# A change to a kernel

A Trainium2 kernel in raw Bass. Each change is traced through the code before it is run; then its result is given, and at the end why.

## The kernel

This version passes the check below. Parts that the changes do not touch are left out, as marked.

~~~python
import numpy as np
import concourse.bass as bass
from concourse import mybir
from contextlib import ExitStack
fp32 = mybir.dt.float32
fp32r = mybir.dt.float32r
int32 = mybir.dt.int32
uint32 = mybir.dt.uint32
ALU = mybir.AluOpType
ACT = mybir.ActivationFunctionType
AX = mybir.AxisListType
def gated_block_kernel(nc, x, ctx, g_xattn, g_ffn, wq, bq, wk, bk, wv, bv, gqw, gkw, wo, bo,
                       Wq, Bq, Wk, Bk, Wv, Bv, Wo, Bo, router_w, router_b, W1, b1, W2, b2,
                       ln1_g, ln1_b, ln2_g, ln2_b, out):
    B, S, D = x.shape
    H = 16
    DH = D // H
    E, _, F = W1.shape
    P = 128
    TT = S // P
    KD = D // P
    NT = B * TT
    NTOK = B * S
    NF = F // P
    EPS = 1e-5
    SCALE = DH ** -0.5
    G = 4
    HG = H // G
    SLOT = 256
    SA = SLOT // P
    MAXS = NTOK // SLOT + E - 1
    COLS = (MAXS + 1) * SA
    PAD = 2 * NTOK
    qk_dram = nc.dram_tensor("qk_dram", (4, 2, P, S), fp32, kind="Internal").ap()
    m_dram = nc.dram_tensor("m_dram", (2, 32, 4, 32), fp32, kind="Internal").ap()
    x1_dram = nc.dram_tensor("x1_dram", (NTOK, D), fp32, kind="Internal").ap()
    res_dram = nc.dram_tensor("res_dram", (NTOK, D), fp32, kind="Internal").ap()
    xf_dram = nc.dram_tensor("xf_dram", (NTOK, D), fp32, kind="Internal").ap()
    es = ExitStack()
    with es:
        def sb(name, shape, dt=fp32):
            return es.enter_context(nc.sbuf_tensor(name, shape, dt))
        def psum(name, shape):
            return es.enter_context(nc.psum_tensor(name, shape, fp32))
        def sem(name):
            return es.enter_context(nc.semaphore(name))
# ... lines 47 to 49 left out
        rows_bc = sb("rows_bc", [P, 9, D])
        BO, BO2, BV, G1, B1, RW, G2, B2, GRW = range(9)
# ... lines 52 to 60 left out
        t_r = sb("t_r", [P, TT, D])
# ... lines 62 to 75 left out
        mv = [sb(f"mv{l}", [P, TT, 2]) for l in range(3)]
        var_eps = sb("var_eps", [P, TT])
        rstd = [sb(f"rstd{l}", [P, TT]) for l in range(3)]
        rg = sb("rg", [P, TT])
        kb = sb("kb", [P, TT])
        dots, means, rstds = sb("dots", [P, NT]), sb("means", [P, NT]), sb("rstds", [P, NT])
        keys = sb("keys", [P, NT])
        b2_bc = sb("b2_bc", [P, E, D])
        with ExitStack() as attention:
            def att(name, shape, dt=fp32):
                return attention.enter_context(nc.sbuf_tensor(name, shape, dt))
            W1_sb = att("W1_sb", [P, E * KD, F])
            xc = att("xc", [P, 2 * TT, D])
            xcT = att("xcT", [P, 2 * KD, S])
            oC = att("oC", [P, 2 * KD, S])
# ... lines 91 to 95 left out
            HL = att("HL", [P, 4, 2, S], fp32r)
            QS = att("QS", [P, H // 2, S], fp32r)
            KS = att("KS", [P, H // 2, S], fp32r)
# ... lines 99 to 114 left out
        slot_xT = sb("slot_xT", [P, 2, KD, SLOT], fp32r)
        W2_hi = [sb(f"W2_hi{e}", [P, NF, D], fp32r) for e in range(E)]
        before = sb("before", [P, P])
# ... lines 118 to 121 left out
        lo_is, hi_is = sb("lo_is", [P, P]), sb("hi_is", [P, COLS])
        token_id = sb("token_id", [P, NT])
        slot_x = sb("slot_x", [P, SA, D])
        slot_z = sb("slot_z", [P, SA, D])
        slot_xb = sb("slot_xb", [P, SA, D])
        slot_x1 = sb("slot_x1", [P, SA, D])
        hi_hot = sb("hi_hot", [P, 2, NT, COLS], fp32r)
        hi_f = sb("hi_f", [P, NT])
        ids, load_ids = sb("ids", [P, COLS], int32), sb("load_ids", [P, COLS], int32)
        ids_now, load_now, load_next_ids = sb("ids_now", [P, SA], int32), sb("load_now", [P, SA], int32), sb("load_next_ids", [P, SA], int32)
        r_int, r_int2 = sb("r_int", [P, NT], int32), sb("r_int2", [P, NT], int32)
        r_f = sb("r_f", [P, NT])
        onehot, upto, place = sb("onehot", [P, E, NT]), sb("upto", [P, E, NT]), sb("place", [P, E, NT])
# ... lines 135 to 141 left out
        sc, side = [[psum(f"{n}{i}", [P, 512]) for i in range(2)] for n in ("sc", "side")]
        pv = psum("pv", [P, 512])
        SEMS = {}
        def sems(names):
            return [SEMS.setdefault(n, sem(n)) for n in names.split()]
        x_loaded, c_loaded, w_loaded, W_loaded, gates_loaded = sems("x_loaded c_loaded w_loaded W_loaded gates_loaded")
        pool_ready, stack_ready, v1_ready, consts_ready, gates_ready = sems("pool_ready stack_ready v1_ready consts_ready gates_ready")
        bn_done, ve_done = sems("bn_done ve_done")
        mv_done, rstd_done = sems("mv_done0 mv_done1 mv_done2"), sems("rstd_done0 rstd_done1 rstd_done2")
# ... lines 151 to 159 left out
        r_done, dot_done, xn_done, xfm_done, xf_done, keys_ready = sems("r_done dot_done xn_done xfm_done xf_done keys_ready")
        w2_loaded, route_step, onehot_done, counts_full, ends_ready, tok_id = sems(
            "w2_loaded route_step onehot_done counts_full ends_ready tok_id")
        slot_x_loaded, slot_x1_loaded, slot_ids, slot_free, xb_ready, slot_out, out_stored, slot_T, slot_xh, slot_xT_done = sems(
            "slot_x_loaded slot_x1_loaded slot_ids slot_free xb_ready slot_out out_stored slot_T slot_xh slot_xT_done")
        hot_done, ids_full, ids_ready = sems("hot_done ids_full ids_ready")
        hid_full, hid_done, hid_split, slot_mv, slot_ve, slot_rstd, z_step, y_full, y_free, w_high, w_split_dve, x0_ready, w_early, xg1_done, x1b_done, early_split, xf_last, ids0_ready = sems(
            "hid_full hid_done hid_split slot_mv slot_ve slot_rstd z_step y_full y_free w_high w_split_dve x0_ready w_early xg1_done x1b_done early_split xf_last ids0_ready")
        av_v = av[:, :].rearrange("p (n d) -> p n d", d=32)
        pool_passed, dve_passed = sems("pool_passed dve_passed")
        W_LOADS, W_LOADS2 = 2 + 5 + 8 + 1 + 4, 3 + 16
        CONSTS = 12
        POOL_CONSTS = 6
        EARLY_LOADS, W2_LOADS = KD + 2 * 2, (E - 1) * KD + 2 * (E - 2) + 2
        TOK_CONSTS = 6
        def pair_of(g, hh):
            return 2 * g + hh // 2, hh % 2
        def maximum_of(m):
            return m // 16, m // 8 % 2, m // 2 % 4, 1 - m % 2
        def rows_of(c, n):
            return slice(64 * c, 64 * c + n)
        UNITS = 16 * G
        AHEAD = 24
        PV_AFTER = 5
        BLOCKS = {-92: ("cT", 0, 0), -90: ("cT", 1, 0), -89: ("xT", 0, 0), -88: ("xT", 1, 0), -82: ("gv", 0, 0),
# ... lines 185 to 188 left out
        EVICT = {-91: ("cT", 0), -89: ("cT", 1), -88: ("xT", 0), -87: ("xT", 1), -49: ("sT", 0), -48: ("sT", 1),
                 -44: ("q", 0), -41: ("q", 1), -39: ("k", 0), -36: ("k", 1)}
        VECTOR = {-103: (("x", 0),), -101: (("x", 1),), -100: (("x", 2),), -98: (("x", 3), ("x", TT)),
# ... lines 192 to 198 left out
        QUEUE = {-117: ("load", 0), -42: ("store", 0), -39: ("store", 1), -37: ("store", 2), -34: ("store", 3),
                 -31: ("stack", 0), -22: ("stack", 1), -10: ("stack", 2), 2: ("stack", 3)}
        QUEUE.update({16 * g - 8: ("maxima", g) for g in range(G)})
        GPSIMD = {-98: "ln0", -90: "bias", -59: "ln1", -53: "x1", -47: "residual", 80: "ln2", 113: "xf"}
        GPSIMD.update({16 * g + 20: ("an", g) for g in range(G)})
        FIRST_LAYERS = {14 + 14 * i: i for i in range(E * KD)}
        EARLY = [(w, part) for w in (0, 1, 3) for part in range(2)]
        SPLITS = {202 + 4 * i: i for i in range(2 * 3)}
        SECOND_LAYERS = {144 + 10 * i: i for i in range(2 * E)}
        BEGIN = -54
        END = B * UNITS
        OVER = 7
        FIRST_PART = [("cT", 0), ("cT", 1), ("xT", 0), ("xT", 1), ("gv", 0), ("Q", 0), ("V", 0), ("Q", 1), ("V", 1), ("Y", 0), ("Y", 1)]
        LEAD = FIRST_PART + [("sT", 0), ("sT", 1), ("q", 0), ("q", 1), ("k", 0), ("k", 1), ("v", 0), ("v", 1)]
        def at(table, u):
            return [(b, table[u - b * UNITS]) for b in range(B) if u - b * UNITS in table and (b > 0 or u >= -8)]
        def side_bank(task, i):
            return 1 if task in ("gv", "V") else 0 if task == "Q" else i % 2
        def wait(eng, s, value):
            if isinstance(value, int) and value <= 0:
                return
            eng.wait_ge(s, value)
        def release(task, n, b):
            return {"xT": (xT_done, b * 2 + n + 1), "cT": (cT_done, b * 2 + n + 1), "gv": (g4_done, b + 1),
                    "Q": (t1_done, b * 2 + n + 1), "V": (o_done, b * 2 + n + 1), "Y": (x1_done, b * 2 + n + 1),
                    "sT": (sT_done, b * 2 + n + 1), "q": (lo_done, b * 4 + n + 1), "k": (lo_done, b * 4 + n + 3),
                    "v": (v_done, b * 2 + n + 1), "O": (r_done, b * 2 + n + 1)}[task]
        def sp_program(sp):
            def load_weight(n, ap, s):
                sp.dma_start(w_sb[n][:, :, :], ap.rearrange("(k p) n -> p k n", p=P)).then_inc(s, 16)
            def load_batch(b):
                wait(sp, x1_stored, b * 16)
                wait(sp, src_done, b * TT)
                sp.dma_start(xin[:, :, :], x[b, :, :].rearrange("(t p) d -> p t d", p=P)).then_inc(x_loaded, 16)
                wait(sp, cT_full, b * 2)
                sp.dma_start(cin[:, :, :], ctx[b, :, :].rearrange("(t p) d -> p t d", p=P)).then_inc(c_loaded, 16)
            def store_qk(b, j):
                if j == 0:
                    for g in range(G):
                        wait(sp, stack_loaded[g], b * 192)
                sp.wait_ge(lo_done, b * 4 + j + 1)
                sp.dma_start(qk_dram[j, :, :, :].rearrange("h p n -> p h n"), HL[:, j, :, :].bitcast(fp32)).then_inc(qk_stored[j], 16)
# ... lines 241 to 254 left out
            def move_maxima(b, g):
                sp.wait_ge(mT_done, b * G + g + 1)
                sp.dma_start(m_dram[g % 2, :, :, :].rearrange("y a i -> a y i"), mT[:, g % 2, :]).then_inc(m_stored, 16)
                sp.wait_ge(m_stored, b * 16 * G + 16 * (g + 1))
                for c in range(2):
                    sp.dma_start(QS[64 * c + 48:64 * c + 50, 2 * g:2 * g + 2, :].bitcast(fp32),
                                 m_dram[g % 2, :, :, :].rearrange("(h u c k) a i -> c h u (k a i)", h=2, u=2, c=2)[c]).then_inc(m_loaded[g % 2], 16)
# ... lines 262 to 291 left out
            def load_first(e, k):
                sp.dma_start(W1_sb[:, e * KD + k, :], W1[e, k * P:(k + 1) * P, :]).then_inc(w_early if e < 1 else w2_loaded, 16)
            def load_second(e, half):
                if e == 0 and half == 0:
                    for s, v in ((x1_stored, B * 16), (src_done, B * TT), (cT_full, B * 2), (t1_done, B * 2), (csum_done, B * 2),
                                 (Q_full, B * 2), (V_full, B * 2), (Y_full, B * 2)):
                        sp.wait_ge(s, v)
                    sp.dma_start(b1_col[:, :], b1.rearrange("e (f p) -> p (e f)", p=P), allow_slow_non_contiguous=True).then_inc(w2_loaded, 16)
                    sp.dma_start(b2_bc[:, :, :], b2.partition_broadcast(P)).then_inc(w2_loaded, 16)
                n = NF // 2
                sp.dma_start(W2_sb[e][:, half * n:(half + 1) * n, :], W2[e, half * n * P:(half + 1) * n * P, :].rearrange("(k p) d -> p k d", p=P)).then_inc(w_early if e < 2 else w2_loaded, 16)
            for u in range(BEGIN, END):
                for b, (what, i) in at(QUEUE, u):
                    if what == "load" and b > 1:
                        load_batch(b)
# ... lines 307 to 311 left out
                    elif what == "maxima":
                        move_maxima(b, i)
                if u in FIRST_LAYERS:
                    load_first(FIRST_LAYERS[u] // KD, FIRST_LAYERS[u] % KD)
                if u in SECOND_LAYERS:
                    load_second(SECOND_LAYERS[u] // 2, SECOND_LAYERS[u] % 2)
            sp.wait_ge(xf_done, B * TT)
            sp.dma_start(xf_dram[(B - 1) * S:B * S, :].rearrange("(t p) d -> p t d", p=P), t_r[:, :, :]).then_inc(xf_last, 16)
        def pool_program(pool):
            nc.gpsimd.memset(ident[:, :], 0.0).then_inc(pool_ready, 1)
            nc.gpsimd.memset(mhalf[:, :], -0.5).then_inc(pool_ready, 1)
            pool.wait_ge(pool_ready, 2)
            nc.gpsimd.affine_select(out=ident[:, :], in_=ident[:, :], compare_op=ALU.not_equal, fill=1.0,
                                    base=0, pattern=[[-1, P]], channel_multiplier=1).then_inc(pool_ready, 1)
            steps = [0]
            def rsqrt(b, l):
                steps[0] += 1
                pool.wait_ge(mv_done[l], b * TT + TT)
                nc.gpsimd.tensor_scalar(var_eps[:, :], mv[l][:, :, 1], EPS, None, ALU.add).then_inc(ve_done, 1)
                pool.wait_ge(ve_done, steps[0])
                nc.gpsimd.tensor_tensor(rstd[l][:, :], var_eps[:, :], mhalf[:, :], ALU.pow).then_inc(rstd_done[l], 1)
                pool.wait_ge(rstd_done[l], b + 1)
            def token_rows(dram, b):
                return dram[b * S:(b + 1) * S, :].rearrange("(t p) d -> p t d", p=P)
            def scale(b):
                rsqrt(b, 0)
                nc.gpsimd.tensor_tensor(rg[:, :], rstd[0][:, :], gqw_col[:, :], ALU.mult).then_inc(rg_done, 1)
            def bias(b):
                pool.wait_ge(xg_done, b * TT + TT)
                if b == 0:
                    pool.wait_ge(consts_ready, CONSTS)
                for t in range(TT):
                    nc.gpsimd.tensor_tensor(xin[:, t, :], xin[:, t, :], rows_bc[:, BO, :], ALU.add).then_inc(xb_done, 1)
            def src_scale(b):
                rsqrt(b, 1)
            def store_x1(b):
                for t in range(TT):
                    pool.wait_ge(src_done, b * TT + t + 1)
                    nc.gpsimd.tensor_tensor(xin[:, t, :], xin[:, t, :], rows_bc[:, B2, :], ALU.add).then_inc(x1b_done, 1)
                pool.wait_ge(x1b_done, b * TT + TT)
                pool.dma_start(token_rows(x1_dram, b), xin[:, :, :]).then_inc(x1_stored, 16)
            def residual(b):
                pool.wait_ge(sT_full, b * 2 + 2)
                for t in range(TT):
                    nc.gpsimd.tensor_tensor(t_a[:, t, :], t_a[:, t, :], rows_bc[:, BO2, :], ALU.add).then_inc(res_done, 1)
                pool.wait_ge(res_done, b * TT + TT)
                pool.dma_start(token_rows(res_dram, b), t_a[:, :, :]).then_inc(res_stored, 16)
                if b == 0:
                    load_residual(0)
            def load_residual(b):
                pool.wait_ge(res_stored, b * 16 + 16)
                pool.dma_start(t_r[:, :, :], token_rows(res_dram, b)).then_inc(r_loaded, 16)
            def ffn_scale(b):
                rsqrt(b, 2)
                nc.gpsimd.tensor_copy(rstds[:, b * TT:(b + 1) * TT], rstd[2][:, :]).then_inc(keys_ready, 1)
            def ffn_input(b):
                for t in range(TT):
                    pool.wait_ge(xn_done, b * TT + t + 1)
                    nc.gpsimd.tensor_tensor(t_r[:, t, :], t_r[:, t, :], rows_bc[:, G1, :], ALU.mult).then_inc(xfm_done, 1)
                for t in range(TT):
                    pool.wait_ge(xfm_done, b * TT + t + 1)
                    nc.gpsimd.tensor_tensor(t_r[:, t, :], t_r[:, t, :], rows_bc[:, B1, :], ALU.add).then_inc(xf_done, 1)
                pool.wait_ge(xf_done, b * TT + TT)
                pool.dma_start(token_rows(xf_dram, b), t_r[:, :, :]).then_inc(xf_stored, 16)
                if b < B - 1:
                    pool.wait_ge(xf_stored, b * 16 + 16)
                    load_residual(b + 1)
            nc.gpsimd.memset(KS[:, :, :].bitcast(fp32), 1.0).then_inc(stack_ready, 1)
            pool.wait_ge(stack_ready, 1)
            pool.wait_ge(gates_loaded, 48)
# ... lines 382 to 387 left out
            def split_early(w, part):
                n = (KD, NF)[w % 2] // 2
                whole, high, low = [t[:, part * n:(part + 1) * n, :] for t in expert_weights(w)]
                if (w, part) == EARLY[0][:2]:
                    pool.wait_ge(w_early, EARLY_LOADS * 16)
                    pool.wait_ge(pv_done, (B - 1) * 16)
                    for j in range(4):
                        pool.wait_ge(qk_stored[j], B * 16)
                nc.gpsimd.tensor_copy(high, whole).then_inc(early_split, 1)
                pool.wait_ge(early_split, 2 * EARLY.index((w, part)) + 1)
                nc.gpsimd.tensor_tensor(low, whole, high.bitcast(fp32), ALU.subtract).then_inc(early_split, 1)
            def routing_constants():
                pool.wait_ge(sc_full, END)
                for t, pattern, base_id, per_row in ((thresholds, [[SLOT, NTOK // SLOT]], 0, 0), (lo_is, [[1, P]], 0, 0),
                                                     (hi_is, [[P, COLS]], 0, 0), (token_id, [[P, NT]], -PAD, 1), (expert_id, [[1, E]], 0, 0)):
                    nc.gpsimd.iota(t[:, :], pattern, base=base_id, channel_multiplier=per_row, allow_small_or_imprecise_dtypes=True).then_inc(tok_id, 1)
                nc.gpsimd.memset(ones[:, :], 1.0).then_inc(pool_ready, 1)
                nc.gpsimd.memset(before[:, :], 0.0).then_inc(pool_ready, 1)
                nc.gpsimd.memset(not_first[:, :, :], 1.0).then_inc(pool_ready, 1)
                pool.wait_ge(pool_ready, POOL_CONSTS)
                nc.gpsimd.memset(not_first[:, :, 0], 0.0).then_inc(pool_ready, 1)
                nc.gpsimd.affine_select(out=before[:, :], in_=before[:, :], compare_op=ALU.is_gt, fill=-1.0,
                                        base=0, pattern=[[1, P]], channel_multiplier=-1).then_inc(tok_id, 1)
            def normalised(b, g):
                pool.wait_ge(rec_done, b * G + g + 1)
                wait(pool, aT_done, b * 2 + g // 2)
                nc.gpsimd.tensor_tensor(an[:, :, g % 2, :], av_v[:, :, 0:DH], rec[:, :].unsqueeze(2).broadcast_to([P, S // 32, DH]), ALU.mult).then_inc(an_done, 1)
            for u in range(BEGIN, END + OVER):
# ... lines 416 to 426 left out
                    elif what == "residual":
                        residual(b)
                    elif what == "ln2":
                        ffn_scale(b)
                    elif what == "xf":
                        ffn_input(b)
                if u in SPLITS:
                    split_early(*EARLY[SPLITS[u]])
            routing_constants()
            ffn_scale(B - 1)
            tail_pool(pool)
        def act_program(act):
            act.wait_ge(gates_loaded, 48)
            nc.scalar.activation(tg[:, :], gates[:, :], ACT.Tanh).then_inc(gates_ready, 1)
            def side_work(task, i, b):
                bank = side[side_bank(task, i)]
                if task == "xT":
                    act.wait_ge(xT_full, b * 2 + i + 1)
                    nc.scalar.activation(xT[:, i, :], bank[:, :], ACT.Identity, accum_out=xsum[:, i:i + 1]).then_inc(xT_done, 1)
                elif task == "cT":
                    act.wait_ge(cT_full, b * 2 + i + 1)
                    nc.scalar.activation(cT[:, i, :], bank[:, :], ACT.Identity).then_inc(cT_done, 1)
                elif task == "sT":
                    act.wait_ge(sT_full, b * 2 + i + 1)
                    nc.scalar.activation(srcT[:, i, :], bank[:, :], ACT.Identity).then_inc(sT_done, 1)
                elif task in "qk":
                    j = i + 2 * (task == "k")
                    act.wait_ge(qk_full, b * 4 + j + 1)
                    wait(act, qk_stored[j], b * 16)
                    nc.scalar.activation(HL[:, j, 0, :], bank[:, :], ACT.Identity, bias=cols[:, 3 + j // 2, i:i + 1]).then_inc(hi_done, 1)
            def probabilities(u):
                n, c = u // 2, u % 2
                act.wait_ge(sc_full, u + 1)
                if c == 0:
                    wait(act, pv_done, (n - 8) // 2 + 1)
                nc.scalar.activation(probs[:, n % 8, c * 512:(c + 1) * 512], sc[c][:, :], ACT.Exp, scale=SCALE).then_inc(exp_done, 1)
# ... lines 463 to 470 left out
        def dve_program(dve):
            bn = [0]
            def stats_of(b, l, src, t):
                if t < TT:
                    bn[0] += 1
                    nc.vector.bn_stats(stats[:, t, :], src[:, t, :]).then_inc(bn_done, 1)
                if t == TT:
                    dve.wait_ge(bn_done, bn[0])
                    for t in range(TT):
                        nc.vector.bn_aggr(mv[l][:, t, :], stats[:, t, :]).then_inc(mv_done[l], 1)
# ... lines 481 to 630 left out
            side_work("r", 0, B - 1)
            side_work("r", 1, B - 1)
            side_work("O", 1, B - 1)
            for task, tiles in (("r", range(2, TT + 1)), ("dot", range(TT))):
                for t in tiles:
                    side_work(task, t, B - 1)
            tail_dve(dve)
        def pe_program(pe):
            before_side = [None, None]
            def transposes(bank, src, c, full):
                for t in range(TT):
                    last = nc.tensor.transpose(bank[:, t * P:(t + 1) * P], src[:, t, c * P:(c + 1) * P], ident[:, :])
                last.then_inc(full, 1)
            def features_out(bank, w, c, src, k, full):
                last = nc.tensor.matmul(bank[:, :], w[:, k, c * P:(c + 1) * P], src[:, k, :], start=(k == 0), stop=(k == KD - 1))
                if k == KD - 1:
                    last.then_inc(full, 1)
            def tokens_out(bank, w, j, src, tt, full):
                t = 2 * j + tt
                for k in range(KD):
                    last = nc.tensor.matmul(bank[:, tt * D:(tt + 1) * D], src[:, k, t * P:(t + 1) * P], w[:, k, :], start=(k == 0), stop=(k == KD - 1))
                if tt == 1:
                    last.then_inc(full, 1)
            def side_work(task, i, half, b):
                bank = side[side_bank(task, i)]
                if half == 0:
                    if before_side[side_bank(task, i)]:
                        wait(pe, *before_side[side_bank(task, i)])
                    before_side[side_bank(task, i)] = release(task, i, b)
                if task == "xT":
                    pe.wait_ge(xg_done, b * TT + TT)
                    transposes(bank, t_a, i, xT_full)
                elif task == "cT":
                    pe.wait_ge(c_loaded, b * 16 + 16)
                    transposes(bank, cin, i, cT_full)
                elif task == "gv":
                    pe.wait_ge(xT_done, b * 2 + 2)
                    pe.wait_ge(csum_done, b * 2 + 2)
                    for a, (w, s) in enumerate((("wq", xsum), ("wk", csum))):
                        for c in range(KD):
                            for k in range(KD):
                                last = nc.tensor.matmul(bank[:, a * KD + c:a * KD + c + 1], w_sb[w][:, k, c * P:(c + 1) * P], s[:, k:k + 1], start=(k == 0), stop=(k == KD - 1))
                    last.then_inc(gv_full, 1)
                elif task == "Q":
                    features_out(bank, w_sb["wq"], i, xT, half, Q_full)
                elif task == "V":
                    features_out(bank, w_sb["wv"], i, cT, half, V_full)
                elif task == "Y":
                    pe.wait_ge(o_done, b * 2 + 2)
                    tokens_out(bank, w_sb["wo"], i, oT, half, Y_full)
                elif task == "sT":
                    pe.wait_ge(src_done, b * TT + TT)
                    transposes(bank, t_a, i, sT_full)
                elif task in "qk":
                    pe.wait_ge(sT_done, b * 2 + 2)
                    features_out(bank, w_sb["W" + task], i, srcT, half, qk_full)
                elif task == "v":
                    tokens_out(bank, w_sb["Wv"], i, srcT, half, v_full)
                elif task == "O":
                    pe.wait_ge(aT_done, b * 2 + 2)
                    tokens_out(bank, w_sb["Wo"], i, aT, half, O_full)
            def score_for_maxima(m):
                g, u, chunk, c = maximum_of(m)
                if m % 16 == 0:
                    pe.wait_ge(stack_loaded[g % G], g // G * 192 + 192)
                wait(pe, max_done, m - 2)
                rows, pair = rows_of(c, 48), 2 * (g % G) + u
                nc.tensor.matmul(amax[m % 3][:, :], QS[rows, pair, chunk * P:(chunk + 1) * P], KS[rows, pair, :], start=True, stop=True).then_inc(A_full, 1)
            def score(u):
                g, kc, c = u // 16, u // 4 % 4, u % 2
                if u % 16 == 0:
                    pe.wait_ge(m_loaded[g % 2], 32 * (g // 2 + 1))
                wait(pe, exp_done, u - 1)
                rows, pair = rows_of(c, 50), 2 * (g % G) + u // 2 % 2
                nc.tensor.matmul(sc[c][:, :], KS[rows, pair, kc * P:(kc + 1) * P], QS[rows, pair, :], start=True, stop=True).then_inc(sc_full, 1)
            def weighted_values(r):
                b, g, kc = r // 16, r // 4, r % 4
                pe.wait_ge(exp_done, 4 * r + 4)
                if kc == 0:
                    if g % G == 0:
                        pe.wait_ge(v_done, b * 2 + 2)
                    wait(pe, av_done, g)
                for hh in range(HG):
                    pair, c = pair_of(g % G, hh)
                    last = nc.tensor.matmul(pv[32 * hh:32 * hh + 32, :], V1[b % 2][:, kc, 8 * c + pair, :],
                                            probs[:, (2 * r + hh // 2) % 8, c * 512:(c + 1) * 512], start=(kc == 0), stop=(kc == TT - 1))
                last.then_inc(pv_done, 1)
# ... lines 718 to 744 left out
        PARTS = ((0, 0), (1, 0), (0, 1))
        def expert_weights(w):
            e = w // 2
            if w % 2 == 0:
                return [W1_sb[:, e * KD:(e + 1) * KD, :], W1_hi[e][:, :, :], W1_lo[:, e * KD:(e + 1) * KD, :]]
            return [W2_sb[e][:, :, :], W2_hi[e][:, :, :], W2_lo[:, e * NF:(e + 1) * NF, :]]
        def expert_slots(eng):
            first = 0
            for e in range(E):
                end = eng.value_load(ends_i[0:1, e:e + 1], min_val=e + 1, max_val=MAXS - (E - 1 - e))
                yield e, first, end
                first = end
        LATE = (2, 4, 5, 6, 7)
        def split_weights(eng, ops, done, which):
            for w in which:
                whole, high, low = expert_weights(w)
                eng.wait_ge(w_high, LATE.index(w) + 1)
                ops.tensor_tensor(low, whole, high.bitcast(fp32), ALU.subtract).then_inc(done, 1)
        def tail_pool(pool):
            def load_rows(to, dram, at, s):
                for a in range(SA):
                    nc.gpsimd.indirect_dma_start(to[:, a, :], None, dram, bass.IndirectOffsetOnAxis(ap=at[:, a:a + 1], axis=0)).then_inc(s, 16)
# ... lines 767 to 775 left out
            def finish(n):
                pool.wait_ge(slot_ve, n + 1)
                pool.sem_inc(pool_passed, 1)
                nc.gpsimd.tensor_tensor(rstd[0][:, 0:SA], var_eps[:, 0:SA], mhalf[:, 0:SA], ALU.pow).then_inc(slot_rstd, 1)
            def send(n):
                pool.wait_ge(slot_out, n * SA + SA)
                pool.sem_inc(pool_passed, 1)
                for a in range(SA):
                    nc.gpsimd.indirect_dma_start(out_rows, bass.IndirectOffsetOnAxis(ap=ids_now[:, a:a + 1], axis=0), slot_z[:, a, :], None,
                                                 bounds_check=NTOK - 1, oob_is_err=False).then_inc(out_stored, 16)
            def sent(n):
                pool.wait_ge(out_stored, (n + 1) * 16 * SA)
                pool.sem_inc(slot_free, 1)
            for e, first, end in expert_slots(pool):
                with pool.Fori(first, end) as i:
# ... lines 791 to 806 left out
                    sent(i)
                    nc.gpsimd.tensor_copy(ids_now[:, :], ids[:, bass.ds(i * SA, SA)]).then_inc(slot_ids, 1)
                    pool.wait_ge(slot_ids, i * 3 + 3)
                    pool.sem_inc(pool_passed, 1)
# ... lines 811 to 813 left out
        def tail_act(act):
            act.wait_ge(w2_loaded, W2_LOADS * 16)
            act.wait_ge(pv_done, B * 16)
            for w in LATE:
                whole, high, low = expert_weights(w)
                nc.scalar.activation(high, whole, ACT.Identity).then_inc(w_high, 1)
            act.wait_ge(res_stored, B * 16)
            act.wait_ge(ends_ready, 1)
            act.sem_inc(hid_done, 4)
            def x_high(n):
                act.wait_ge(slot_T, n + 1)
                nc.scalar.activation(slot_xT[:, 0, :, :].rearrange("p k n -> p (k n)"), side[0][:, :], ACT.Identity).then_inc(slot_xh, 1)
            x_high(0)
            for e, first, end in expert_slots(act):
                with act.Fori(first, end) as i:
                    for f in range(NF):
                        q = f // 2
                        act.wait_ge(hid_full, i * NF + f + 1)
                        act.wait_ge(hid_split, i * (NF // 2) + q + 1)
                        bias = b1_col[:, e * NF + f:e * NF + f + 1]
                        nc.scalar.activation(hid[:, q % 2, f % 2, :], hid_bank[f % 4], ACT.Relu, bias=bias)
                        nc.scalar.activation(hid_hi[:, f, :], hid_bank[f % 4], ACT.Relu, bias=bias).then_inc(hid_done, 1)
                    x_high(i + 1)
        def tail_dve(dve):
            dve.wait_ge(keys_ready, B)
            dve.wait_ge(dot_done, B * (TT + 2))
            dve.wait_ge(bn_done, B * 3 * TT)
            step = [0]
            def link(ins):
                step[0] += 1
                ins.then_inc(route_step, 1)
                dve.wait_ge(route_step, step[0])
# ... lines 846 to 850 left out
            link(nc.vector.tensor_copy(r_int[:, :], keys[:, :]))
            link(nc.vector.tensor_tensor(r_f[:, :], r_int[:, :], keys[:, :], ALU.is_gt))
            link(nc.vector.tensor_tensor(r_int2[:, :], r_int[:, :], r_f[:, :], ALU.subtract))
            link(nc.vector.tensor_scalar(r_int[:, :], r_int2[:, :], E - 1, None, ALU.bitwise_and))
            nc.vector.tensor_tensor(onehot[:, :, :], r_int[:, :].unsqueeze(1).broadcast_to([P, E, NT]), expert_id[:, :].unsqueeze(2).broadcast_to([P, E, NT]), ALU.is_equal).then_inc(onehot_done, 1)
            for t in range(TT):
                nc.vector.scalar_tensor_tensor(t_r[:, t, :], t_r[:, t, :], mv[2][:, t, 0:1], rows_bc[:, G1, :], ALU.subtract, ALU.mult).then_inc(xg1_done, 1)
            dve.wait_ge(counts_full, 1)
            count = pv[:, E * NT:2 * E * NT].rearrange("p (e t) -> p e t", e=E)
            link(nc.vector.tensor_tensor_scan(upto[:, :, :].rearrange("p e t -> p (e t)"), not_first[:, :, :].rearrange("p e t -> p (e t)"), pv[:, E * NT:2 * E * NT], 0.0, ALU.mult, ALU.add))
            link(nc.vector.tensor_tensor(n_over[:, :, :], thresholds[:, :].unsqueeze(1).broadcast_to([P, E, NTOK // SLOT]), upto[:, :, NT - 1:NT].broadcast_to([P, E, NTOK // SLOT]), ALU.is_lt))
            link(nc.vector.reduce_sum(n_slots[:, :], n_over[:, :, :], AX.X))
            link(nc.vector.tensor_scalar(n_slots[:, :], n_slots[:, :], 1.0, None, ALU.max))
            link(nc.vector.tensor_tensor_scan(ends[:, :], ones[:, 0:E], n_slots[:, :], 0.0, ALU.mult, ALU.add))
            nc.vector.tensor_copy(ends_i[:, :], ends[:, :]).then_inc(ends_ready, 1)
            nc.vector.tensor_tensor(place[:, :, :], upto[:, :, :], pv[:, 0:E * NT].rearrange("p (e t) -> p e t", e=E), ALU.add).then_inc(route_step, 1)
            step[0] += 1
            link(nc.vector.tensor_tensor(base[:, :], ends[:, :], n_slots[:, :], ALU.subtract))
# ... lines 869 to 873 left out
            link(nc.vector.tensor_tensor(hi_f[:, :], pos_f[:, :], lo_i[:, :], ALU.subtract))
            nc.vector.tensor_tensor(hi_hot[:, 0, :, :], hi_is[:, :].unsqueeze(1).broadcast_to([P, NT, COLS]), hi_f[:, :].unsqueeze(2).broadcast_to([P, NT, COLS]), ALU.is_equal).then_inc(hot_done, 1)
            def low_hot(t):
                nc.vector.tensor_tensor(lo_hot[:, t:t + 4, :], lo_is[:, :].unsqueeze(1).broadcast_to([P, 4, P]), lo_i[:, t:t + 4].unsqueeze(2).broadcast_to([P, 4, P]), ALU.is_equal).then_inc(hot_done, 1)
            low_hot(0)
            dve.wait_ge(hot_done, 1)
            nc.vector.tensor_tensor(hi_hot[:, 1, :, :], hi_hot[:, 0, :, :].bitcast(fp32), token_id[:, :].unsqueeze(2).broadcast_to([P, NT, COLS]), ALU.mult).then_inc(hot_done, 1)
            dve.wait_ge(rstd_done[2], B)
            dve.wait_ge(xg1_done, TT)
            for t in range(TT):
                nc.vector.scalar_tensor_tensor(t_r[:, t, :], t_r[:, t, :], rstd[2][:, t:t + 1], rows_bc[:, B1, :], ALU.mult, ALU.add).then_inc(xf_done, 1)
                if t > 0:
                    low_hot(4 * t)
            dve.wait_ge(ids_full, 1)
            nc.vector.tensor_scalar(load_ids[:, :], pv[:, 0:COLS], float(PAD), float(NTOK - 1), ALU.add, ALU.min).then_inc(ids_ready, 1)
            nc.vector.tensor_scalar(ids[:, :], pv[:, 0:COLS], float(PAD), None, ALU.add).then_inc(ids_ready, 1)
            nc.vector.memset(slot_xb[:, :, :], 0.0).then_inc(x0_ready, 1)
            split_weights(dve, nc.vector, w_split_dve, (4, 5, 6, 7))
            dve.wait_ge(w2_loaded, W2_LOADS * 16)
            dve.sem_inc(hid_split, 2)
            def x_low(n):
                dve.wait_ge(slot_xh, n + 1)
                nc.vector.tensor_tensor(slot_xT[:, 1, :, :].rearrange("p k n -> p (k n)"), side[0][:, :], slot_xT[:, 0, :, :].bitcast(fp32).rearrange("p k n -> p (k n)"), ALU.subtract).then_inc(slot_xT_done, 1)
            def split_hidden(i, q):
                dve.wait_ge(hid_done, i * NF + 2 * q + 2 + 4)
                high, low = [h[:, 2 * q:2 * q + 2, :] for h in (hid_hi, hid_lo)]
                nc.vector.tensor_tensor(low, hid[:, q % 2, :, :], high.bitcast(fp32), ALU.subtract).then_inc(hid_split, 1)
            def residual(n):
                dve.wait_ge(xb_ready, n + 1)
                dve.wait_ge(slot_free, n + 1)
                dve.wait_ge(y_full, n + 1)
                nc.vector.tensor_tensor(slot_z[:, 0, :], amax[0][:, 0:D], slot_xb[:, 0, :], ALU.add).then_inc(z_step, 1)
                nc.vector.tensor_tensor(slot_z[:, 1, :], amax[1][:, 0:D], slot_xb[:, 1, :], ALU.add).then_inc(y_free, 1)
                dve.wait_ge(y_free, n + 1)
                dve.sem_inc(z_step, 1)
            def add_bias(e, n):
                dve.wait_ge(slot_x_loaded, (n + 1) * 16 * SA)
                nc.vector.tensor_tensor(slot_xb[:, :, :], slot_x[:, :, :], b2_bc[:, e:e + 1, :].broadcast_to([P, SA, D]), ALU.add).then_inc(xb_ready, 1)
            def slot_stats(n):
                for a in range(SA):
                    dve.wait_ge(z_step, n * 8 + 2)
                    nc.vector.bn_stats(stats[:, a, :], slot_z[:, a, :]).then_inc(z_step, 1)
                dve.wait_ge(z_step, n * 8 + 4)
                dve.sem_inc(dve_passed, 1)
                for a in range(SA):
                    nc.vector.bn_aggr(mv[0][:, a, :], stats[:, a, :]).then_inc(slot_mv, 1)
                dve.wait_ge(slot_mv, n * SA + SA)
                nc.vector.tensor_scalar(var_eps[:, 0:SA], mv[0][:, 0:SA, 1], EPS, None, ALU.add).then_inc(slot_ve, 1)
            def layernorm(n):
                dve.wait_ge(slot_rstd, n + 1)
                for a in range(SA):
                    nc.vector.tensor_scalar(slot_z[:, a, :], slot_z[:, a, :], mv[0][:, a, 0:1], rstd[0][:, a:a + 1], ALU.subtract, ALU.mult).then_inc(z_step, 1)
                for a in range(SA):
                    dve.wait_ge(z_step, n * 8 + 5 + a)
                    nc.vector.tensor_tensor(slot_z[:, a, :], slot_z[:, a, :], rows_bc[:, G2, :], ALU.mult).then_inc(z_step, 1)
                dve.wait_ge(slot_x1_loaded, (n + 1) * 16 * SA)
                for a in range(SA):
                    dve.wait_ge(z_step, n * 8 + 7 + a)
                    nc.vector.tensor_tensor(slot_z[:, a, :], slot_z[:, a, :], slot_x1[:, a, :], ALU.add).then_inc(slot_out, 1)
            x_low(0)
            dve.wait_ge(x0_ready, 1)
            dve.sem_inc(xb_ready, 1)
            for e, first, end in expert_slots(dve):
                with dve.Fori(first, end) as i:
                    residual(i)
                    add_bias(e, i)
                    split_hidden(i, 0)
# ... lines 941 to 949 left out
        def tail_pe(pe):
# ... lines 951 to 963 left out
            def transpose_x(n):
                pe.wait_ge(slot_x_loaded, (n + 1) * 16 * SA)
                for k in range(KD):
                    for a in range(SA):
                        last = nc.tensor.transpose(side[0][:, k * SLOT + a * P:k * SLOT + (a + 1) * P], slot_x[:, a, k * P:(k + 1) * P], ident[:, :])
                last.then_inc(slot_T, 1)
            def up(e, i, f):
                pe.wait_ge(hid_done, i * NF + f + 1)
                steps = [(k, part) for k in range(KD) for part in PARTS]
                for k, (xp, wp) in steps:
                    w = (W1_hi[e][:, k, f * P:(f + 1) * P], W1_lo[:, e * KD + k, f * P:(f + 1) * P])[wp]
                    last = nc.tensor.matmul(hid_bank[f % 4], w, slot_xT[:, xp, k, :], start=((k, (xp, wp)) == steps[0]), stop=((k, (xp, wp)) == steps[-1]))
                last.then_inc(hid_full, 1)
            def down(e, i, f):
                pe.wait_ge(hid_split, i * (NF // 2) + f // 2 + 3)
                if f == 0:
                    pe.wait_ge(y_free, i + 1)
                for a in range(SA):
                    for xp, wp in PARTS:
                        w = (W2_hi[e][:, f, :], W2_lo[:, e * NF + f, :])[wp]
                        last = nc.tensor.matmul(amax[a][:, 0:D], (hid_hi, hid_lo)[xp][:, f, a * P:(a + 1) * P], w, start=(f == 0 and (xp, wp) == PARTS[0]), stop=(f == NF - 1 and (xp, wp) == PARTS[-1]))
                if f == NF - 1:
                    last.then_inc(y_full, 1)
            transpose_x(0)
            for e, first, end in expert_slots(pe):
                wait(pe, early_split, 2 * len(EARLY))
                wait(pe, w_split_dve, (0, 1, 3, 5)[e])
                with pe.Fori(first, end) as i:
                    pe.wait_ge(slot_xT_done, i + 1)
                    for f in range(NF):
                        up(e, i, f)
                        if f >= 4:
                            down(e, i, f - 4)
                    transpose_x(i + 1)
                    for f in range(NF - 4, NF):
# ... lines 999 to 1003 left out
        def _(sp):
            sp_program(sp)
        @block.gpsimd
        def _(pool):
            pool_program(pool)
        @block.scalar
        def _(act):
            act_program(act)
        @block.vector
        def _(dve):
            dve_program(dve)
        @block.tensor
        def _(pe):
            pe_program(pe)
_INS = ["x", "ctx_1024", "g_xattn", "g_ffn",
# ... lines 1019 to 1023 left out
def kernel(**inputs):
# ... lines 1025 to 1028 left out
    for name in _INS:
        a = np.ascontiguousarray(inputs[name])
        arrays[f"in_{name}"] = a
        args.append(nc.dram_tensor(f"in_{name}", a.shape, mybir.dt.from_np(a.dtype), kind="ExternalInput").ap())
    out = nc.dram_tensor("out_dram", (4, 512, 256), fp32, kind="ExternalOutput").ap()
# ... lines 1034 to 1037 left out
~~~

## The check

Each version is built for the chip and then run in the instruction-level simulator with its race detector on. The run must end, and the outputs must be finite and agree with the reference within bounds. A version can fail by a data race, a semaphore race, a deadlock, NaN or inf, wrong values, a read of memory that it has not written, or a refusal by the build. The simulator fills memory that was never written with NaN and refuses most reads of bytes that still belong to an earlier tile.

## Change 1, to the kernel above

~~~diff
--- before.py
+++ after.py
@@ -81,6 +81,7 @@
         dots, means, rstds = sb("dots", [P, NT]), sb("means", [P, NT]), sb("rstds", [P, NT])
         keys = sb("keys", [P, NT])
         b2_bc = sb("b2_bc", [P, E, D])
+        norm_cols = sb("norm_cols", [P, 2, KD])
         with ExitStack() as attention:
             def att(name, shape, dt=fp32):
                 return attention.enter_context(nc.sbuf_tensor(name, shape, dt))
@@ -125,6 +126,7 @@
         slot_z = sb("slot_z", [P, SA, D])
         slot_xb = sb("slot_xb", [P, SA, D])
         slot_x1 = sb("slot_x1", [P, SA, D])
+        x32 = sb("x32", [P, KD, SLOT])
         hi_hot = sb("hi_hot", [P, 2, NT, COLS], fp32r)
         hi_f = sb("hi_f", [P, NT])
         ids, load_ids = sb("ids", [P, COLS], int32), sb("load_ids", [P, COLS], int32)
@@ -163,14 +165,14 @@
         slot_x_loaded, slot_x1_loaded, slot_ids, slot_free, xb_ready, slot_out, out_stored, slot_T, slot_xh, slot_xT_done = sems(
             "slot_x_loaded slot_x1_loaded slot_ids slot_free xb_ready slot_out out_stored slot_T slot_xh slot_xT_done")
         hot_done, ids_full, ids_ready = sems("hot_done ids_full ids_ready")
-        hid_full, hid_done, hid_split, slot_mv, slot_ve, slot_rstd, z_step, y_full, y_free, w_high, w_split_dve, x0_ready, w_early, xg1_done, x1b_done, early_split, xf_last, ids0_ready = sems(
-            "hid_full hid_done hid_split slot_mv slot_ve slot_rstd z_step y_full y_free w_high w_split_dve x0_ready w_early xg1_done x1b_done early_split xf_last ids0_ready")
+        hid_full, hid_done, hid_split, slot_mv, slot_ve, slot_rstd, z_step, y_full, y_free, w_high, w_split_dve, x0_ready, w_early, xg1_done, x1b_done, early_split, xf_last, ids0_ready, b2_loaded, b2_ready, xb_scaled, x32_done = sems(
+            "hid_full hid_done hid_split slot_mv slot_ve slot_rstd z_step y_full y_free w_high w_split_dve x0_ready w_early xg1_done x1b_done early_split xf_last ids0_ready b2_loaded b2_ready xb_scaled x32_done")
         av_v = av[:, :].rearrange("p (n d) -> p n d", d=32)
         pool_passed, dve_passed = sems("pool_passed dve_passed")
         W_LOADS, W_LOADS2 = 2 + 5 + 8 + 1 + 4, 3 + 16
         CONSTS = 12
         POOL_CONSTS = 6
-        EARLY_LOADS, W2_LOADS = KD + 2 * 2, (E - 1) * KD + 2 * (E - 2) + 2
+        EARLY_LOADS, W2_LOADS = KD + 2 * 2, (E - 1) * KD + 2 * (E - 2) + 3
         TOK_CONSTS = 6
         def pair_of(g, hh):
             return 2 * g + hh // 2, hh % 2
@@ -297,7 +299,9 @@
                                  (Q_full, B * 2), (V_full, B * 2), (Y_full, B * 2)):
                         sp.wait_ge(s, v)
                     sp.dma_start(b1_col[:, :], b1.rearrange("e (f p) -> p (e f)", p=P), allow_slow_non_contiguous=True).then_inc(w2_loaded, 16)
-                    sp.dma_start(b2_bc[:, :, :], b2.partition_broadcast(P)).then_inc(w2_loaded, 16)
+                    sp.dma_start(b2_bc[:, :, :], b2.partition_broadcast(P)).then_inc(b2_loaded, 16)
+                    for i, v in enumerate((ln1_g, ln1_b)):
+                        sp.dma_start(norm_cols[:, i, :], v.rearrange("(k p) -> p k", p=P), allow_slow_non_contiguous=True).then_inc(w2_loaded, 16)
                 n = NF // 2
                 sp.dma_start(W2_sb[e][:, half * n:(half + 1) * n, :], W2[e, half * n * P:(half + 1) * n * P, :].rearrange("(k p) d -> p k d", p=P)).then_inc(w_early if e < 2 else w2_loaded, 16)
             for u in range(BEGIN, END):
@@ -315,7 +319,7 @@
                     load_first(FIRST_LAYERS[u] // KD, FIRST_LAYERS[u] % KD)
                 if u in SECOND_LAYERS:
                     load_second(SECOND_LAYERS[u] // 2, SECOND_LAYERS[u] % 2)
-            sp.wait_ge(xf_done, B * TT)
+            sp.wait_ge(xn_done, B * TT)
             sp.dma_start(xf_dram[(B - 1) * S:B * S, :].rearrange("(t p) d -> p t d", p=P), t_r[:, :, :]).then_inc(xf_last, 16)
         def pool_program(pool):
             nc.gpsimd.memset(ident[:, :], 0.0).then_inc(pool_ready, 1)
@@ -365,13 +369,7 @@
                 rsqrt(b, 2)
                 nc.gpsimd.tensor_copy(rstds[:, b * TT:(b + 1) * TT], rstd[2][:, :]).then_inc(keys_ready, 1)
             def ffn_input(b):
-                for t in range(TT):
-                    pool.wait_ge(xn_done, b * TT + t + 1)
-                    nc.gpsimd.tensor_tensor(t_r[:, t, :], t_r[:, t, :], rows_bc[:, G1, :], ALU.mult).then_inc(xfm_done, 1)
-                for t in range(TT):
-                    pool.wait_ge(xfm_done, b * TT + t + 1)
-                    nc.gpsimd.tensor_tensor(t_r[:, t, :], t_r[:, t, :], rows_bc[:, B1, :], ALU.add).then_inc(xf_done, 1)
-                pool.wait_ge(xf_done, b * TT + TT)
+                pool.wait_ge(xn_done, b * TT + TT)
                 pool.dma_start(token_rows(xf_dram, b), t_r[:, :, :]).then_inc(xf_stored, 16)
                 if b < B - 1:
                     pool.wait_ge(xf_stored, b * 16 + 16)
@@ -430,6 +428,9 @@
                         ffn_scale(b)
                     elif what == "xf":
                         ffn_input(b)
+                if u == 200:
+                    pool.wait_ge(b2_loaded, 16)
+                    nc.gpsimd.tensor_tensor(b2_bc[:, :, :], b2_bc[:, :, :], rows_bc[:, B1:B1 + 1, :].broadcast_to([P, E, D]), ALU.add).then_inc(b2_ready, 1)
                 if u in SPLITS:
                     split_early(*EARLY[SPLITS[u]])
             routing_constants()
@@ -634,7 +635,7 @@
             for task, tiles in (("r", range(2, TT + 1)), ("dot", range(TT))):
                 for t in tiles:
                     side_work(task, t, B - 1)
-            tail_dve(dve)
+            tail_dve(dve, lambda t: side_work("xn", t, B - 1))
         def pe_program(pe):
             before_side = [None, None]
             def transposes(bank, src, c, full):
@@ -821,8 +822,9 @@
             act.wait_ge(ends_ready, 1)
             act.sem_inc(hid_done, 4)
             def x_high(n):
-                act.wait_ge(slot_T, n + 1)
-                nc.scalar.activation(slot_xT[:, 0, :, :].rearrange("p k n -> p (k n)"), side[0][:, :], ACT.Identity).then_inc(slot_xh, 1)
+                for k in range(KD):
+                    act.wait_ge(x32_done, n * KD + k + 1)
+                    nc.scalar.activation(slot_xT[:, 0, k, :], x32[:, k, :], ACT.Identity).then_inc(slot_xh, 1)
             x_high(0)
             for e, first, end in expert_slots(act):
                 with act.Fori(first, end) as i:
@@ -834,7 +836,7 @@
                         nc.scalar.activation(hid[:, q % 2, f % 2, :], hid_bank[f % 4], ACT.Relu, bias=bias)
                         nc.scalar.activation(hid_hi[:, f, :], hid_bank[f % 4], ACT.Relu, bias=bias).then_inc(hid_done, 1)
                     x_high(i + 1)
-        def tail_dve(dve):
+        def tail_dve(dve, side_work_xn):
             dve.wait_ge(keys_ready, B)
             dve.wait_ge(dot_done, B * (TT + 2))
             dve.wait_ge(bn_done, B * 3 * TT)
@@ -854,7 +856,7 @@
             link(nc.vector.tensor_scalar(r_int[:, :], r_int2[:, :], E - 1, None, ALU.bitwise_and))
             nc.vector.tensor_tensor(onehot[:, :, :], r_int[:, :].unsqueeze(1).broadcast_to([P, E, NT]), expert_id[:, :].unsqueeze(2).broadcast_to([P, E, NT]), ALU.is_equal).then_inc(onehot_done, 1)
             for t in range(TT):
-                nc.vector.scalar_tensor_tensor(t_r[:, t, :], t_r[:, t, :], mv[2][:, t, 0:1], rows_bc[:, G1, :], ALU.subtract, ALU.mult).then_inc(xg1_done, 1)
+                side_work_xn(t)
             dve.wait_ge(counts_full, 1)
             count = pv[:, E * NT:2 * E * NT].rearrange("p (e t) -> p e t", e=E)
             link(nc.vector.tensor_tensor_scan(upto[:, :, :].rearrange("p e t -> p (e t)"), not_first[:, :, :].rearrange("p e t -> p (e t)"), pv[:, E * NT:2 * E * NT], 0.0, ALU.mult, ALU.add))
@@ -878,12 +880,8 @@
             low_hot(0)
             dve.wait_ge(hot_done, 1)
             nc.vector.tensor_tensor(hi_hot[:, 1, :, :], hi_hot[:, 0, :, :].bitcast(fp32), token_id[:, :].unsqueeze(2).broadcast_to([P, NT, COLS]), ALU.mult).then_inc(hot_done, 1)
-            dve.wait_ge(rstd_done[2], B)
-            dve.wait_ge(xg1_done, TT)
-            for t in range(TT):
-                nc.vector.scalar_tensor_tensor(t_r[:, t, :], t_r[:, t, :], rstd[2][:, t:t + 1], rows_bc[:, B1, :], ALU.mult, ALU.add).then_inc(xf_done, 1)
-                if t > 0:
-                    low_hot(4 * t)
+            for t in range(1, TT):
+                low_hot(4 * t)
             dve.wait_ge(ids_full, 1)
             nc.vector.tensor_scalar(load_ids[:, :], pv[:, 0:COLS], float(PAD), float(NTOK - 1), ALU.add, ALU.min).then_inc(ids_ready, 1)
             nc.vector.tensor_scalar(ids[:, :], pv[:, 0:COLS], float(PAD), None, ALU.add).then_inc(ids_ready, 1)
@@ -892,8 +890,12 @@
             dve.wait_ge(w2_loaded, W2_LOADS * 16)
             dve.sem_inc(hid_split, 2)
             def x_low(n):
-                dve.wait_ge(slot_xh, n + 1)
-                nc.vector.tensor_tensor(slot_xT[:, 1, :, :].rearrange("p k n -> p (k n)"), side[0][:, :], slot_xT[:, 0, :, :].bitcast(fp32).rearrange("p k n -> p (k n)"), ALU.subtract).then_inc(slot_xT_done, 1)
+                dve.wait_ge(slot_T, n + 1)
+                for k in range(KD):
+                    nc.vector.tensor_scalar(x32[:, k, :], side[0][:, k * SLOT:(k + 1) * SLOT], norm_cols[:, 0, k:k + 1], norm_cols[:, 1, k:k + 1], ALU.mult, ALU.add).then_inc(x32_done, 1)
+                for k in range(KD):
+                    dve.wait_ge(slot_xh, n * KD + k + 1)
+                    nc.vector.tensor_tensor(slot_xT[:, 1, k, :], x32[:, k, :], slot_xT[:, 0, k, :].bitcast(fp32), ALU.subtract).then_inc(slot_xT_done, 1)
             def split_hidden(i, q):
                 dve.wait_ge(hid_done, i * NF + 2 * q + 2 + 4)
                 high, low = [h[:, 2 * q:2 * q + 2, :] for h in (hid_hi, hid_lo)]
@@ -908,7 +910,9 @@
                 dve.sem_inc(z_step, 1)
             def add_bias(e, n):
                 dve.wait_ge(slot_x_loaded, (n + 1) * 16 * SA)
-                nc.vector.tensor_tensor(slot_xb[:, :, :], slot_x[:, :, :], b2_bc[:, e:e + 1, :].broadcast_to([P, SA, D]), ALU.add).then_inc(xb_ready, 1)
+                nc.vector.tensor_tensor(slot_xb[:, :, :], slot_x[:, :, :], rows_bc[:, G1:G1 + 1, :].broadcast_to([P, SA, D]), ALU.mult).then_inc(xb_scaled, 1)
+                dve.wait_ge(xb_scaled, n + 1)
+                nc.vector.tensor_tensor(slot_xb[:, :, :], slot_xb[:, :, :], b2_bc[:, e:e + 1, :].broadcast_to([P, SA, D]), ALU.add).then_inc(xb_ready, 1)
             def slot_stats(n):
                 for a in range(SA):
                     dve.wait_ge(z_step, n * 8 + 2)
@@ -931,6 +935,7 @@
                     dve.wait_ge(z_step, n * 8 + 7 + a)
                     nc.vector.tensor_tensor(slot_z[:, a, :], slot_z[:, a, :], slot_x1[:, a, :], ALU.add).then_inc(slot_out, 1)
             x_low(0)
+            dve.wait_ge(b2_ready, 1)
             dve.wait_ge(x0_ready, 1)
             dve.sem_inc(xb_ready, 1)
             for e, first, end in expert_slots(dve):
@@ -989,7 +994,7 @@
                 wait(pe, early_split, 2 * len(EARLY))
                 wait(pe, w_split_dve, (0, 1, 3, 5)[e])
                 with pe.Fori(first, end) as i:
-                    pe.wait_ge(slot_xT_done, i + 1)
+                    pe.wait_ge(slot_xT_done, i * KD + KD)
                     for f in range(NF):
                         up(e, i, f)
                         if f >= 4:
~~~

### Trace

1. Diff, in order.
- `norm_cols` [P,2,KD], placed before the attention stack; `x32` [P,KD,SLOT] among the later tensors; four semaphores.
- `W2_LOADS` ends in `+ 3`.
- SP: `b2_bc` load moves to `b2_loaded`; two `norm_cols` loads go on `w2_loaded`; the final `xf_dram` store waits `xn_done`.
- Pool: `ffn_input` loses both affine passes; at u == 200 the B1 row is added into `b2_bc`.
- ACT: `x_high` reads `x32` instead of `side[0]`, KD pieces.
- DVE: `tail_dve` runs task "xn" for the last batch; the G1 and B1 passes over `t_r` go; `x_low` makes `x32`; `add_bias` multiplies by G1 first; a `b2_ready` wait appears.
- PE: `slot_xT_done` wait becomes `i * KD + KD`.

2. Sizes. `out` is (4, 512, 256): B=4, S=512, D=256, KD=2, TT=4, SLOT=256, SA=2. E and F come from an argument shape that is not printed; LATE ends at w=7 and the tuple `(0, 1, 3, 5)[e]` has four entries, so E=4. `norm_cols` adds 16 bytes per partition, `x32` 2048. Many tensors are unprinted, so the total cannot be formed. Four more semaphores against the 256 on the core, of which some are reserved: the printed names stay below that.

3. Does `W2_LOADS` count right? It is 3*2 + 2*2 + 3 = 13. Increments on `w2_loaded`: `load_first` for e=1..3, 6; `load_second` for e=2,3, 4; `b1_col`, 1; `norm_cols`, 2. The sum is 13. ACT and DVE both wait 13*16 = 208, the full total, so no partial DMA count can satisfy either.

4. `norm_cols` load: `v.rearrange("(k p) -> p k", p=P)` gives [128,2], as does `norm_cols[:, i, :]`. The destination is SBUF, partitions in dim 0. First reader is `x_low(0)`, after `dve.wait_ge(w2_loaded, W2_LOADS * 16)`. Written before the first read.

5. Pool at u == 200. Loop bound is END + OVER = 256 + 7, so 200 is reached once. `pool.wait_ge(b2_loaded, 16)` needs SP at u=144. SP there waits `x1_stored` 64; Pool's "x1" for b=3 falls at -53+192 = 139, before 200. `src_done` 16 is already waited in that same `store_x1`. The other values belong to work feeding src for b=3. Could Pool be the one SP waits on? Its contribution is already issued, and at u=202 Pool waits on the later `w_early` loads anyway. No cycle.

6. Is row B1 of `rows_bc` present for Pool at u=200? The load is unprinted, but Pool waited `consts_ready` 12 in `bias(0)` and read no less than DVE's `xn_done` 8 in `ffn_input(1)` at u=177. The last shown use of B1 by Pool in the old code, at u=113, had no stronger wait. Operands are SBUF fp32, [P,E,D] each after broadcasting, legal on GpSimd. DVE reads `b2_bc` only after `dve.wait_ge(b2_ready, 1)`.

7. Batches 0..2: `ffn_input(b)` waits `xn_done` b*4+4, then stores `t_r`. For b=1 this is 8. The next residual load into `t_r` still waits `xf_stored`. No printed write of `t_r` stands between xn and the store.

8. Last batch. `side_work_xn(t)` runs after `keys_ready` B. The removed wait was `rstd_done[2], B`; does anything replace it? `ffn_scale` increments `keys_ready` only after `rsqrt`, which waits `rstd_done[l]` b+1. `dve.wait_ge(keys_ready, B)` therefore covers all four. The dot reads of `t_r` end under `dot_done` B*(TT+2), the stats reads under `bn_done`. Xn then overwrites in place and brings `xn_done` to 16, SP's value. The xn body is left out; nothing printed lets it wait on a later event.

9. Who still waits `xf_done`, `xfm_done` or `xg1_done`? In printed code nobody does: SP's, Pool's and DVE's waits are all gone. Left-out tail lines cannot be judged. `low_hot` for t=1,2,3 still issues the same increments on `hot_done`.

10. Arithmetic. `slot_x` is now the normalised row without gain. Transposed into `side[0]`, piece k holds features k*128+p, and `norm_cols[:, 0, k:k + 1]` is the gain of that feature; the shift is index 1. The residual path gives xhat*G1 + (b2+B1). Both equal the old gained row, plus b2 in the residual. Do ln1_g/ln1_b and rows G1/B1 name the same vectors? The row loads are left out; the names agree.

11. `x_low(0)`: DVE waits `slot_T` 1, writes x32[0], x32[1], `x32_done` 1, 2. ACT waits 1 then 2, writes the high parts, `slot_xh` 1, 2. DVE waits those and subtracts, `slot_xT_done` 1, 2. PE trip 0 waits 0*2+2 = 2. Trip 3: DVE slot_T 4, `x32_done` 7, 8, `slot_xh` 7, 8, PE waits 8. Last trip L: `x_high(L+1)` and the old `x_low(L+1)` form the same pair, and counts advance by 2 each.
The `tensor_scalar` has one PSUM tensor input and two fp32 [P,1] pointers, which the VectorE rules permit.

12. Can `x32` be rewritten too early? Before x32 for n+1, DVE waits `slot_T` n+2. PE issued that after `slot_xT_done` (n+1)*KD, so DVE's subtracts and, through `slot_xh`, ACT's reads are complete. The same chain protects `side[0]`: PE's `transpose_x(i+1)` follows the trip-i wait.

13. Slot_xT: ACT lost `slot_T`. Does it overwrite operands of a running `up`? `x32_done` for n+1 follows DVE's `slot_T` wait, and PE's transposes follow every `up` of trip i, matmuls completing in order as the Trainium skill's TensorE page states. ACT's write is ordered through DVE.

14. New ACT-on-DVE dependence: a hang? `x_high(i+1)` stands last in ACT's trip, after all `hid_done` increments. DVE's splits need only those. ACT's next Relu needs PE's `up`, which already needed `x_low`. The initial `x_low(0)` needs ACT through its late splits and `ends_ready`, all before DVE's point. No cycle on any printed placement of `x_low(i+1)`.

15. `add_bias`: the multiply writes `slot_xb`, increments `xb_scaled`; the add waits n+1, once per trip. This orders the same-engine read after write, which the skill's VectorE page says DRAIN does not. The overwrite of `slot_xb` follows `residual(i)`: `y_free` orders the second add; the first is on an in-order queue ahead of it, as before. A loader of `slot_x` waiting `xb_ready` would cover the multiply too. `xb_ready` remains 1 from `sem_inc`, then one per trip.

16. Placement shift. `x32` moves `hi_hot` and later tensors by 2 KiB inside storage once held by attention tensors. `hi_hot`, `ids` and `onehot` are written by DVE in its tail. If `thresholds`, `expert_id` or `ones` lie behind, Pool writes them after `sc_full` END and after the `rec_done` 16 that `normalised(3, 3)` waits for at u = 260. Their declarations and the freed layout are left out, so an overlap can be neither shown nor excluded. `x32` itself is first written after `slot_T` 1.

17. Weighing. No printed line yields a fault. The riskiest new access is the `x32` hand-off; `dve.wait_ge(slot_xh, n * KD + k + 1)` together with the `slot_T` wait closes it. Remaining risk is unseen: the moved storage, total space, and any left-out wait using a changed count. The forecast is a pass; second choice would be a data race by storage reuse.

Verdict before the run: it passes the check (chance of passing: 77 in 100).

### Result

The version passed the check. It also gave the right result on a Trainium2 chip.

## Why change 1 passed

A near version failed with a data race:

~~~text
PsumBankConflict: PSUM bank conflict (core 0): Activation READ(side0) and the earlier DVE READ(side0) both use PSUM bank 5, partitions 0-31, and nothing orders them: the earlier instruction is DVE instruction #665 and engine Activation is only synchronized with DVE instructions through #658.
[cut]
~~~

From that version to this one:

~~~diff
--- before.py
+++ after.py
@@ -823,7 +823,7 @@
             act.sem_inc(hid_done, 4)
             def x_high(n):
-                act.wait_ge(slot_T, n + 1)
                 for k in range(KD):
-                    nc.scalar.activation(slot_xT[:, 0, k, :], side[0][:, k * SLOT:(k + 1) * SLOT], ACT.Identity, bias=norm_cols[:, 1, k:k + 1], scale=norm_cols[:, 0, k:k + 1]).then_inc(slot_xh, 1)
+                    act.wait_ge(x32_done, n * KD + k + 1)
+                    nc.scalar.activation(slot_xT[:, 0, k, :], x32[:, k, :], ACT.Identity).then_inc(slot_xh, 1)
             x_high(0)
             for e, first, end in expert_slots(act):
@@ -894,7 +894,7 @@
                 for k in range(KD):
                     nc.vector.tensor_scalar(x32[:, k, :], side[0][:, k * SLOT:(k + 1) * SLOT], norm_cols[:, 0, k:k + 1], norm_cols[:, 1, k:k + 1], ALU.mult, ALU.add).then_inc(x32_done, 1)
-                dve.wait_ge(x32_done, n * KD + KD)
-                dve.wait_ge(slot_xh, n * KD + KD)
-                nc.vector.tensor_tensor(slot_xT[:, 1, :, :], x32[:, :, :], slot_xT[:, 0, :, :].bitcast(fp32), ALU.subtract).then_inc(slot_xT_done, 1)
+                for k in range(KD):
+                    dve.wait_ge(slot_xh, n * KD + k + 1)
+                    nc.vector.tensor_tensor(slot_xT[:, 1, k, :], x32[:, k, :], slot_xT[:, 0, k, :].bitcast(fp32), ALU.subtract).then_inc(slot_xT_done, 1)
             def split_hidden(i, q):
                 dve.wait_ge(hid_done, i * NF + 2 * q + 2 + 4)
@@ -995,5 +995,5 @@
                 wait(pe, w_split_dve, (0, 1, 3, 5)[e])
                 with pe.Fori(first, end) as i:
-                    pe.wait_ge(slot_xT_done, i + 1)
+                    pe.wait_ge(slot_xT_done, i * KD + KD)
                     for f in range(NF):
                         up(e, i, f)
~~~

The easiest place to break was `side[0]`, one PSUM bank. `x_low` now reads it after `dve.wait_ge(slot_T, n + 1)` alone, without first waiting for `slot_xh` as the old `x_low` did. That is safe because ACT no longer touches the bank: `x_high` waits `act.wait_ge(x32_done, n * KD + k + 1)` and reads `x32[:, k, :]` from SBUF. DVE is then the only reader, and PE refills the bank only after `slot_xT_done` reaches `i * KD + KD`.

The near version had `act.wait_ge(slot_T, n + 1)` followed by an activation on `side[0]`, while DVE's `tensor_scalar` read `side[0]` under the same wait. The message names that pair: Activation READ(side0) against the earlier DVE READ(side0), bank 5, with Activation synchronized with DVE only through #658 while the read is #665. Two reads do conflict: the Trainium skill's PSUM page says two engines in one bank and quadrant at once collide, ScalarE-read with VectorE-read included, with wrong data. The rule thus comes from both the message and that page. In the kernel before the change, `dve.wait_ge(slot_xh, n + 1)` ordered DVE's read behind ACT's. The near version on a chip: not run.

The trace in hindsight. Steps 11 to 13 decided it: they follow `x32_done`, `slot_xh`, `slot_T` and `slot_xT_done` with correct counts. None asks whether ACT and DVE could read `side[0]` together. Step 12 guards the bank against PE only, and ACT's departure is merely recorded in step 1.

Step 6 is false: "The last shown use of B1 by Pool in the old code, at u=113". "xf" runs at 113 + 64b, so at 113, 177 and 241; 113 is the first. That step also rests on an unprinted load and on the old code's waits.

Steps 8, 9, 14 and 16 lean on left-out lines. The pass settles step 2's space total, and step 16's overlap doubt for the checked run.

To carry over. When a change makes one of two PSUM readers stop waiting for the other, check that ScalarE and VectorE no longer both read that bank, or that a semaphore still orders them, since two reads collide as well.
